# A change to a kernel

A Trainium2 kernel in raw Bass for eight cores. Each change is traced through the code before it is run; then its result is given, and at the end why.

## The inputs

From the reference program:

~~~python
kernel_name = 'mk_seq_postln_d1_jaxref_1024_4cdcf6'
def setup_inputs(seed: int = 0):
    np.random.seed(seed)
    _w = jnp.asarray
    def _L0_attn_setup():
        import jax, jax.numpy as jnp
        import numpy as np
        D_MODEL = 1024
        N_HEADS = 16
        def get_freqs(seq, n_dim):
            inv = 1.0 / 10000.0 ** (jnp.arange(0, n_dim, 2, dtype=jnp.float32) / n_dim)
            pos = jnp.arange(seq, dtype=jnp.float32)
            return pos[:, None] * inv[None, :]
        def rope(x, freq):
            xf = x.astype(jnp.float32)
            x1 = xf[..., 0::2]
            x2 = xf[..., 1::2]
            cos = jnp.cos(freq)[None, :, None, :]
            sin = jnp.sin(freq)[None, :, None, :]
            r1 = x1 * cos - x2 * sin
            r2 = x1 * sin + x2 * cos
            out = jnp.stack([r1, r2], axis=-1).reshape(x.shape)
            return out.astype(x.dtype)
        key = jax.random.key(seed)
        k1, k2, k3, k4, k5 = jax.random.split(key, 5)
        batch, seq = (2, 2048)
        x = jax.random.normal(k1, (batch, seq, D_MODEL), dtype=jnp.float16)
        scale = jnp.float16(0.02)
        qw = jax.random.normal(k2, (D_MODEL, D_MODEL), dtype=jnp.float16) * scale
        kw = jax.random.normal(k3, (D_MODEL, D_MODEL), dtype=jnp.float16) * scale
        vw = jax.random.normal(k4, (D_MODEL, D_MODEL), dtype=jnp.float16) * scale
        ow = jax.random.normal(k5, (D_MODEL, D_MODEL), dtype=jnp.float16) * scale
        return {'x': x, 'qw': qw, 'kw': kw, 'vw': vw, 'ow': ow}
    _L0_attn_in = _L0_attn_setup()
    def _L0_ffn_setup():
        import jax, jax.numpy as jnp
        import numpy as np
        H = 1024
        I = 4096
        E = 4
        LN_EPS = 1e-12
        def _layer_norm(x, gamma, beta, eps=LN_EPS):
            mu = jnp.mean(x, axis=-1, keepdims=True)
            var = jnp.mean(jnp.square(x - mu), axis=-1, keepdims=True)
            return (x - mu) * jax.lax.rsqrt(var + eps) * gamma + beta
        key = jax.random.key(seed)
        ks = jax.random.split(key, 8)
        B, S = (4, 512)
        scale = 0.02
        return {'hidden_states': jax.random.normal(ks[0], (B, S, H), jnp.float32), 'W_router': jax.random.normal(ks[1], (H, E), jnp.float32) * scale, 'W1': jax.random.normal(ks[2], (E, H, I), jnp.float32) * scale, 'b1': jax.random.normal(ks[3], (E, I), jnp.float32) * scale, 'Wo': jax.random.normal(ks[4], (I, H), jnp.float32) * scale, 'bo': jax.random.normal(ks[5], (H,), jnp.float32) * scale, 'ln_gamma': jnp.ones((H,), jnp.float32), 'ln_beta': jnp.zeros((H,), jnp.float32)}
    _L0_ffn_in = _L0_ffn_setup()
    _d = {
        "L0_attn_x": _L0_attn_in["x"],
        "L0_attn_qw": _L0_attn_in["qw"],
        "L0_attn_kw": _L0_attn_in["kw"],
        "L0_attn_vw": _L0_attn_in["vw"],
        "L0_attn_ow": _L0_attn_in["ow"],
        "L0_ffn_W_router": _L0_ffn_in["W_router"],
        "L0_ffn_W1": _L0_ffn_in["W1"],
        "L0_ffn_b1": _L0_ffn_in["b1"],
        "L0_ffn_Wo": _L0_ffn_in["Wo"],
        "L0_ffn_bo": _L0_ffn_in["bo"],
        "L0_ffn_ln_gamma": _L0_ffn_in["ln_gamma"],
        "L0_ffn_ln_beta": _L0_ffn_in["ln_beta"],
    }
    _x0 = _d["L0_attn_x"]
    _d["L0_attn_x"] = jax.random.normal(jax.random.fold_in(jax.random.key(seed), 1), (16, 2048, 1024), dtype=_x0.dtype)
    del _x0
    return _d
~~~

## The kernel

This version passes the check below. Parts that the changes do not touch are left out, as marked.

~~~python
import numpy as np
import concourse.bass as bass
import concourse.mybir as mybir
from concourse.bass_utils import run_bass_kernel_spmd
F32 = mybir.dt.float32
F16 = mybir.dt.float16
I32 = mybir.dt.int32
U8 = mybir.dt.uint8
AF = mybir.ActivationFunctionType
ALU = mybir.AluOpType
AX = mybir.AxisListType
D = 1024
S = 2048
# ... lines 14 to 16 left out
NH = 16
NCH = 8
TG = 512
NTG = S // TG
NP = NH // 2
NGR = NTG * NP
NE = 4
DFF = 4096
NIC = DFF // 128
# ... lines 26 to 29 left out
NBIG = 16
NSMALL = 3
NB = NBIG + NSMALL
NST = 2 * NBIG + NSMALL
# ... lines 34 to 40 left out
        self.nc, self.base, self.at, self.hi = nc, base, lo, hi
    def alloc(self, name, shape, dtype):
        per_part = int(np.prod(shape[1:])) * mybir.dt.size(dtype)
        h = self.nc.alloc_sbuf_tensor_at(name, list(shape), dtype, offset=self.base + self.at)
        self.at += (per_part + 31) // 32 * 32
        assert self.at <= self.hi, (name, self.at, self.hi)
        return h
def build():
# ... lines 49 to 64 left out
    sums_d = nc.dram_tensor("sums", [2, 1024], F32, kind="Internal").ap()
    rec_d = nc.dram_tensor("recs", [2, 1024], F32, kind="Internal").ap()
    gd_d = nc.dram_tensor("gd", [NST, 128, NIC, 2, 128], F16, kind="Internal").ap()
# ... lines 68 to 84 left out
    for name, v in parts:
        v = np.broadcast_to(np.asarray(v, np.float32), (128, np.asarray(v).shape[-1]))
        KO[name] = (sum(c.shape[1] for c in cols), v.shape[1])
# ... lines 88 to 94 left out
    RP = Region(nc, base, 0, FREE0)
    attc_s = RP.alloc("attc", [128, 640], F16)
    id16_s, id64_s, mskt_s, mskq_s, ones_s = (attc_s[:, 128 * i:128 * i + 128] for i in range(5))
    id32_s = RP.alloc("id32", [128, 128], F32)
    vec_s = RP.alloc("vecs", [128, 32], F32)
    eps5_s = RP.alloc("eps5", [128, 1], F32)
    eps12_s = RP.alloc("eps12", [128, 1], F32)
# ... lines 102 to 108 stand in the diff
    RA = Region(nc, base, FREE0, E0)
    qT_s = [RA.alloc(f"qT{p}", [128, S], F16) for p in range(NP)]
    kT_s = [RA.alloc(f"kT{p}", [128, S], F16) for p in range(NP)]
    vp_s = RA.alloc("vp", [128, 12 * 1040], F16)
# ... lines 113 to 121 left out
    xts_s += [RX.alloc(f"xts{i}", [128, NCH * TG], F16) for i in range(1, NTG)]
# ... lines 123 to 126 left out
    RE = Region(nc, base, E0, E1)
# ... lines 128 to 132 left out
    RE = Region(nc, base, E1, CAP)
    raw_s = [RE.alloc(f"raw{i}", [65, 1024], F32) for i in range(3)]
# ... lines 135 to 140 left out
    xrow_s = [RE.alloc(f"xrow{i}", [128, D], F16) for i in range(2)]
    z_s = [RE.alloc(f"z{i}", [128, D], F32) for i in range(2)]
# ... lines 143 to 189 left out
    RW = Region(nc, base, X0, X1)
    woh_s = RW.alloc("woh", [128, NIC * D], F16)
    wol_s = RW.alloc("wol", [128, NIC * D], F16)
    y_s = [RW.alloc(f"y{i}", [128, D], F32) for i in range(2)]
    sq16_s = RW.alloc("sq16", [128, D], F16)
    gt_s = [nc.alloc_sbuf_tensor_at(f"gt{i}", [128, NIC * 256], F16,
# ... lines 196 to 200 left out
    PA = nc.alloc_psum_tensor("PA", [128, 2048], F32)
    PB = nc.alloc_psum_tensor("PB", [128, 1024], F32)
    PC = nc.alloc_psum_tensor("PC", [128, 1024], F32)
    def sem(name):
        return nc.alloc_semaphore(name=f"sem_{name}")
# ... lines 206 to 208 left out
    d_ow, d_wv = sem("d_ow"), sem("d_wv")
    d_wqk = [sem(f"d_wqk{i}") for i in range(2)]
    d_ro = [sem(f"d_ro{i}") for i in range(2)]
    d_xrow = [sem(f"d_xrow{i}") for i in range(2)]
    d_su, d_sl, d_rs, d_bc = sem("d_su"), sem("d_sl"), sem("d_rs"), sem("d_bc")
    d_x1st = [sem(f"d_x1st{i}") for i in range(2)]
# ... lines 215 to 218 left out
    d_gst = [sem(f"d_gst{i}") for i in range(3)]
    d_gt = [[sem(f"d_gt{i}_{q}") for q in range(4)] for i in range(2)]
    d_tail, d_bo = sem("d_tail"), sem("d_bo")
    d_out = [sem(f"d_out{i}") for i in range(2)]
    k_eps = sem("k_eps")
    proj_t, rope_rd, rope_v = sem("proj_t"), sem("rope_rd"), sem("rope_v")
    vproj_t, vev_s, vf_k, vone_v = sem("vproj_t"), sem("vev_s"), sem("vf_k"), sem("vone_v")
    mx_t, mx_v, negc_v, crow_t, crow_k = (sem("mx_t"), sem("mx_v"), sem("negc_v"), sem("crow_t"),
                                          sem("crow_k"))
    sc_t, exp_s, hi_s, lo_p, pv_t = (
        sem("sc_t"), sem("exp_s"), sem("hi_s"), sem("lo_p"), sem("pv_t"))
    raw_k, rc_v, mul_p, ath_p, atl_p = (sem("raw_k"), sem("rc_v"), sem("mul_p"), sem("ath_p"),
                                        sem("atl_p"))
    ow_t, z_v, ms_s, var_v, rt_s, x1_v = (sem("ow_t"), sem("z_v"), sem("ms_s"), sem("var_v"),
                                          sem("rt_s"), sem("x1_v"))
    lg_v, oh_v, rank_t, bin_v, rh_v, id_t, id_v = (
        sem("lg_v"), sem("oh_v"), sem("rank_t"), sem("bin_v"), sem("rh_v"), sem("id_t"),
        sem("id_v"))
# ... lines 237 to 243 stand in the diff
        sem("ovar_v"), sem("ort_s"), sem("out_v"))
    from concourse.bass_core_rust import IndirectOffsetOnAxis
    def group(s, g):
        return s * NGR + g
    def n_units(g):
        return 4 * (g // NP) + 4
    def unit0(s, g):
        qg, p = g // NP, g % NP
        return s * 320 + NP * 2 * qg * (qg + 1) + p * n_units(g)
    def unit_cols(g, kt):
        return max(0, kt - 4 * (g // NP)) * 128
    def split(n):
        return n % 4 != 3
    def splits(n):
        return n + 1 - (n + 1) // 4
    def split_unit(a):
        return a // 3 * 4 + a % 3
    def v_tile(kt):
        k, v = (splits(kt) - 1, vp_s) if split(kt) else (kt // 4, vf_s)
# ... lines 263 to 284 stand in the diff
        return kc_s[:, o:o + n]
    def bin_tiles(b):
        return [2 * b, 2 * b + 1] if b < NBIG else [NBIG + b]
    def bin_cols(b):
        return (256 * b, 256) if b < NBIG else (256 * NBIG + 128 * (b - NBIG), 128)
    NG = NIC * NB
    def sync_prog(E):
# ... lines 292 to 397 left out
        for i in range(2):
            E.wait_ge(d_x1st[i], 16 * 8 * NSEQ)
        E.wait_ge(ow_t, 16 * NSEQ)
        E.wait_ge(z_v, 16 * NSEQ)
# ... lines 402 to 409 left out
        for t in range(NT):
            if t >= 4:
                E.wait_ge(lg_v, t - 3)
            E.dma_start(out=xr_s[t % 4][:],
# ... lines 414 to 431 stand in the diff
                            ).then_inc(d_gt[st % 2][q], 16)
        for k in range(NIC):
            if k < 2:
                E.wait_ge(sll_v, 2 * (NIC * 4 - 1 + k))
# ... lines 436 to 449 stand in the diff
            n = unit0(s, g) + kt
            if split(n):
                a = splits(n) - 1
                c0 = unit_cols(g, kt)
                E.wait_ge(exp_s, n + 1)
                E.wait_ge(hi_s, a + 1)
                if a >= 3:
                    E.wait_ge(pv_t, split_unit(a - 3) + 1)
                E.tensor_tensor(both(elo_s[a % 3])[:, :, c0:512], both(e32_s[a % 3])[:, :, c0:512],
                                both(ehi_s[a % 3])[:, :, c0:512], ALU.subtract).then_inc(lo_p, 1)
        def normalize(s, g, step):
            G, p = group(s, g), g % NP
            raw = raw_s[G % 3]
            if step == 0:
                E.wait_ge(d_bc, 16 * (G + 1))
                if G:
                    E.wait_ge(atl_p, G)
# ... lines 467 to 513 left out
        for ic in range(NIC):
# ... lines 515 to 520 left out
        E.dma_start(out=bo_s[:], in_=bo_d).then_inc(d_bo, 16)
# ... lines 522 to 529 left out
        for st in range(NST):
# ... lines 531 to 547 left out
    def tensor_prog(E):
        E.wait_ge(d_const, 16 * 2)
        def qk_task(s, qd, w, tg):
            u = s * 32 + qd * 8 + w * 4 + tg
            ps = PA[:, (u % 2) * 1024:(u % 2) * 1024 + 1024]
# ... lines 553 to 558 left out
            for dc in range(NCH):
                rhs = xts_s[tg][:, dc * TG:(dc + 1) * TG]
                for eo in range(2):
                    mm = E.matmul(ps[:, eo * 512:(eo + 1) * 512],
                                  wqk_s[qd % 2][w][:, dc * 256 + eo * 128:dc * 256 + eo * 128 + 128],
                                  rhs, start=(dc == 0), stop=(dc == NCH - 1))
            mm.then_inc(proj_t, 1)
        def v_task(s, half, tt):
            u = s * 32 + half * 16 + tt
            ps = PB[:, (u % 2) * 512:(u % 2) * 512 + 512]
            if tt == 0:
                E.wait_ge(d_wv, 16 * (2 * s + half + 1))
            if u >= 2:
                E.wait_ge(vev_s, u - 1)
            for dc in range(NCH):
                c = dc * TG + tt % 4 * 128
                mm = E.matmul(ps, xts_s[tt // 4][:, c:c + 128],
                              wv_s[:, dc * 512:(dc + 1) * 512],
# ... lines 577 to 599 stand in the diff
            if G:
                E.wait_ge(crow_k, 2 * G)
            for h in range(2):
                for j in range(4):
                    mm = E.matmul(PB[96:97, 512 * h + 128 * j:512 * h + 128 * j + 128],
                                  negc_s[:, 4 * h + j:4 * h + j + 1], id16_s,
                                  start=True, stop=True)
            mm.then_inc(crow_t, 1)
        def scores(s, g, kt):
            G, qg, p = group(s, g), g // NP, g % NP
            n = unit0(s, g) + kt
            c0 = unit_cols(g, kt)
            ps = PA[:, (n % 2) * 1024:(n % 2) * 1024 + 1024]
            if n >= 2:
                E.wait_ge(exp_s, n - 1)
                if split(n - 2):
                    E.wait_ge(hi_s, splits(n - 2))
            if kt == 0:
                E.wait_ge(crow_k, 2 * (G + 1))
            for h in range(2):
                r = slice(64 * h, 64 * h + 64)
                E.matmul(ps[:, h * 512 + c0:h * 512 + 512], kT_s[p][r, kt * 128:(kt + 1) * 128],
                         qT_s[p][r, qg * 512 + c0:qg * 512 + 512], start=True, stop=False,
                         tile_position=(64 * h, 0))
            for h in range(2):
                mm = E.matmul(ps[:, h * 512 + c0:h * 512 + 512], ones_s[64 * h:64 * h + 1, :],
                              crow_s[G % 3][64 * h:64 * h + 1, c0:512], start=False,
                              stop=(kt < 4 * qg), tile_position=(64 * h, 0))
            if kt >= 4 * qg:
                for h in range(2):
                    mm = E.matmul(ps[:, h * 512 + c0:h * 512 + c0 + 128], id64_s, mskt_s,
                                  start=False, stop=True)
            mm.then_inc(sc_t, 1)
        def values(s, g, kt):
# ... lines 634 to 636 left out
            if kt == 0 and G:
                E.wait_ge(raw_k, G)
            if split(n):
                a = splits(n) - 1
                E.wait_ge(hi_s, a + 1)
                parts = (ehi_s[a % 3], elo_s[a % 3])
            else:
                E.wait_ge(exp_s, n + 1)
                parts = (ef_s[n // 4 % 2],)
            for lo, src in enumerate(parts):
                if lo:
                    E.wait_ge(lo_p, splits(n))
                for h in range(2):
                    v0 = 65 * (2 * p + h)
                    mm = E.matmul(PB[0:65, h * 512 + c0:h * 512 + 512], v_tile(kt)[:, v0:v0 + 65],
# ... lines 652 to 659 stand in the diff
        def output_part(tt, ps, pairs):
            for c in pairs:
                for lo in range(2):
                    at = (atlo_s if lo else athi_s)[c][:, tt * 128:(tt + 1) * 128]
                    for jg in range(2):
                        mm = E.matmul(ps[:, jg * 512:(jg + 1) * 512], at,
# ... lines 666 to 699 stand in the diff
                E.wait_ge(raw_k, NGR * s)
            for qd in range(4):
                for w in range(2):
                    for tg in range(NTG):
# ... lines 704 to 707 left out
            E.wait_ge(vone_v, s + 1)
            for w in range(2):
                E.wait_ge(d_ro[w], 16 * 32 * (s + 1))
            for g in range(2):
# ... lines 712 to 732 stand in the diff
        E.matmul(PA[:, 0:128], tri_s[:, 0:128], ohh_s[:], start=True, stop=True)
        E.matmul(PA[:, 512:640], tri_s[:, 128:256], ohh_s[:], start=True,
                 stop=True).then_inc(rank_t, 1)
        E.wait_ge(rh_v, 1)
        for t in range(NT):
            mm = E.matmul(PB[:, 0:2 * NST], ohl_s[:, t * 128:(t + 1) * 128],
                          rh_s[:, t * 2 * NST:(t + 1) * 2 * NST],
                          start=(t == 0), stop=(t == NT - 1))
        mm.then_inc(id_t, 1)
        E.wait_ge(id_v, 1)
        def bin_transposes(b):
            for st in bin_tiles(b):
                PX = (PB, PC)[st % 2]
# ... lines 746 to 748 left out
                for c in range(NCH):
                    mm = E.transpose(PX[:, c * 128:(c + 1) * 128],
# ... lines 751 to 758 left out
        for ic in range(NIC):
# ... lines 760 to 762 left out
            for b in range(NB):
# ... lines 764 to 772 left out
                ps = PA[:, (G % 4) * 512:(G % 4) * 512 + n]
# ... lines 774 to 776 left out
                for dc in range(NCH):
# ... lines 778 to 781 left out
                    E.matmul(ps, wh, xh, start=(dc == 0), stop=False)
                    E.matmul(ps, wh, xl, start=False, stop=False)
                    mm = E.matmul(ps, wl, xh, start=False, stop=(dc == NCH - 1))
                mm.then_inc(ff_t, 1)
                low = E.get_value_cache()
                for k in range(16):
                    a = nc.lookup_mloc(w1t_s[ip][k]).addr + 254
                    E.free_register(low.lookup(off * 2 + a).val)
                E.free_register(low.lookup(off * 2).val)
# ... lines 791 to 817 stand in the diff
        def exps(s, g, kt):
            n = unit0(s, g) + kt
            c0 = unit_cols(g, kt)
            ps = both(PA[:, (n % 2) * 1024:(n % 2) * 1024 + 1024])[:, :, c0:512]
            E.wait_ge(sc_t, n + 1)
            if split(n):
                a = splits(n) - 1
                if a >= 3:
                    E.wait_ge(lo_p, a - 2)
                E.activation(both(e32_s[a % 3])[:, :, c0:512], ps, AF.Exp,
                             scale=SCALE).then_inc(exp_s, 1)
                if a >= 3:
                    E.wait_ge(pv_t, split_unit(a - 3) + 1)
                E.activation(both(ehi_s[a % 3])[:, :, c0:512], ps, AF.Exp,
                             scale=SCALE).then_inc(hi_s, 1)
            else:
                if n >= 8:
# ... lines 835 to 846 stand in the diff
            for h in range(2):
                E.activation(crow_s[G % 3][64 * h:64 * h + 1, :],
                             PB[96:97, 512 * h:512 * h + 512], AF.Copy).then_inc(crow_k, 1)
        def layer_norm(s, k, tt):
            t = s * 16 + k * 4 + tt
            E.wait_ge(z_v, t + 1)
            E.activation(sq16a_s[:], z_s[t % 2][:], AF.Square, accum_out=vec_s[:, 10:11])
            E.mul(vec_s[:, 1:2], vec_s[:, 8:9], 1.0 / D)
            E.drain()
            E.square(vec_s[:, 2:3], vec_s[:, 1:2]).then_inc(ms_s, 1)
            E.wait_ge(var_v, t + 1)
            E.activation(vec_s[:, 4:5], vec_s[:, 3:4], AF.Sqrt, bias=eps5_s[:]).then_inc(rt_s, 1)
        for s in range(NSEQ):
            if s > 0:
                E.wait_ge(pv_t, 320 * s)
            for half in range(2):
                for tt in range(16):
                    u = s * 32 + half * 16 + tt
                    E.wait_ge(vproj_t, u + 1)
                    home = v_tile(tt)[:, half * 520:half * 520 + 520].rearrange(
                        "p (h c) -> p h c", c=65)[:, :, 0:64]
                    ps = PB[:, (u % 2) * 512:(u % 2) * 512 + 512]
                    if split(tt):
                        E.activation(home, ps.rearrange("p (h c) -> p h c", c=64),
                                     AF.Copy).then_inc(vev_s, 1)
                    else:
                        st = vst_s[u // 4 % 2]
                        E.activation(st[:], ps, AF.Copy).then_inc(vev_s, 1)
                        E.wait_ge(vev_s, u + 1)
                        E.activation(home, st[:, :].rearrange("p (h c) -> p h c", c=64),
                                     AF.Copy).then_inc(vf_k, 1)
            E.wait_ge(rope_v, 32 * (s + 1))
            for w in range(2):
# ... lines 880 to 901 stand in the diff
            for dc in range(NCH):
                k = ic * 4 + dc // 2
                E.wait_ge(d_slab[k % 2], 16 * (k // 2 + 1))
                E.activation(w1t_s[ic % 2][2 * dc][:],
                             stage_s[k % 2][:, dc % 2 * 512:dc % 2 * 512 + 512],
                             AF.Copy).then_inc(slh_s, 1)
        def high_rows(b):
            for st in bin_tiles(b):
                PX = (PB, PC)[st % 2]
                E.wait_ge(tr_t, st + 1)
                E.activation(xh_all[:, :, st * 128:(st + 1) * 128],
                             PX[:, :].rearrange("p (d c) -> p d c", c=128),
                             AF.Copy).then_inc(trh_s, 1)
# ... lines 915 to 918 left out
        for ic in range(NIC):
# ... lines 920 to 945 left out
        for st in range(NST):
# ... lines 947 to 963 left out
    def route(E):
# ... lines 965 to 971 left out
        one = sm_s[:, 200:208]
# ... lines 973 to 986 left out
        E.tensor_tensor(te(ge_s), te(ge_s), per_e(kc("first")), ALU.mult)
# ... lines 988 to 1119 left out
        E.tensor_copy(a, PB[:, NST:2 * NST])
        E.drain()
        E.scalar_tensor_tensor(v, PB[:, 0:NST], 128.0, a, ALU.mult, ALU.add)
        E.drain()
        E.scalar_tensor_tensor(w, v, 0.0, kc("past"), ALU.is_equal, ALU.mult)
        E.tensor_scalar(a, v, 1.0, 0.0, ALU.subtract, ALU.max)
        E.drain()
        E.scalar_tensor_tensor(v, v, -1.0, w, ALU.add, ALU.add)
        E.tensor_copy(idg_s[:], a)
        E.drain()
        E.tensor_copy(ids_s[:], v)
        E.drain().then_inc(id_v, 1)
    def vector_prog(E):
# ... lines 1133 to 1138 stand in the diff
            cols = slice(tg * TG, (tg + 1) * TG)
            if qd == 0 and w == 0:
                E.wait_ge(d_cs[tg], 32 * (s + 1))
            E.wait_ge(proj_t, u + 1)
            E.tensor_tensor(both(rt1_s), ps, ccs_s[:, cols].unsqueeze(1).broadcast_to([128, 2, TG]),
                            ALU.mult)
            E.tensor_tensor(both(rt2_s), ps, sss_s[:, cols].unsqueeze(1).broadcast_to([128, 2, TG]),
                            ALU.mult).then_inc(rope_rd, 1)
# ... lines 1147 to 1150 left out
            E.tensor_tensor(ro_s[w][:, cols], rt1_s[:, 0:TG], rt2_s[:, TG:2 * TG], ALU.subtract)
            E.tensor_tensor(ro_s[w][:, S + tg * TG:S + (tg + 1) * TG], rt1_s[:, TG:2 * TG],
                            rt2_s[:, 0:TG], ALU.add).then_inc(rope_v, 1)
            E.drain()
# ... lines 1155 to 1200 stand in the diff
                    for tg in range(NTG):
                        rotate(s, qd, w, tg)
            E.wait_ge(vev_s, 32 * (s + 1))
            E.wait_ge(vf_k, 8 * (s + 1))
# ... lines 1205 to 1207 left out
            E.drain().then_inc(vone_v, 1)
            for w in range(2):
                E.wait_ge(d_ro[w], 16 * 32 * (s + 1))
            for g in range(2):
# ... lines 1212 to 1231 stand in the diff
                E.wait_ge(ff_t, (ic - 1) * NB)
            for dc in range(NCH):
                E.wait_ge(slh_s, ic * NCH + dc + 1)
                E.tensor_tensor(w1t_s[ic % 2][2 * dc + 1][:],
                                stage_s[(ic * 4 + dc // 2) % 2][:, dc % 2 * 512:dc % 2 * 512 + 512],
                                w1t_s[ic % 2][2 * dc][:], ALU.subtract).then_inc(sll_v, 1)
        def low_rows(b):
            for st in bin_tiles(b):
                PX = (PB, PC)[st % 2]
                E.wait_ge(trh_s, st + 1)
                E.tensor_tensor(xl_all[:, :, st * 128:(st + 1) * 128],
                                PX[:, :].rearrange("p (d c) -> p d c", c=128),
                                xh_all[:, :, st * 128:(st + 1) * 128],
                                ALU.subtract).then_inc(trl_v, 1)
        w1_low(0)
        low_rows(0)
        for ic in range(NIC):
# ... lines 1249 to 1268 left out
        bank = (PA[:, 0:1024], PA[:, 1024:2048], PB[:, :], PC[:, :])
        for st in range(NST):
# ... lines 1271 to 1273 left out
            E.scalar_tensor_tensor(y[:], bank[st % 4], 1.0, y[:], ALU.mult, ALU.add,
                                   accum_out=vec_s[:, 12:13]).then_inc(tz_v, 1)
# ... lines 1276 to 1367 left out
~~~

## The check

Each version is built for the chip and then run in the instruction-level simulator with its race detector on. The run must end, and the outputs must be finite and agree with the reference within bounds. A version can fail by a data race, a semaphore race, a deadlock, NaN or inf, wrong values, a read of memory that it has not written, or a refusal by the build. The simulator fills memory that was never written with NaN and refuses most reads of bytes that still belong to an earlier tile.

## Change 1, to the kernel above

~~~diff
--- before.py
+++ after.py
@@ -102,7 +102,7 @@
     idg_s = RP.alloc("idg", [128, NST], I32)
     ids_s = RP.alloc("ids", [128, NST], I32)
     bexp_s = RP.alloc("bexp", [128, NB], I32)
-    mxc_s = [RP.alloc(f"mxc{i}", [128, 32], F32) for i in range(2)]
+    mxc_s = [RP.alloc(f"mxc{i}", [128, 64], F32) for i in range(2)]
     negc_s = RP.alloc("negc", [128, 8], F16)
     sm_in = [RP.alloc(f"smin{i}", [128, 8], F32) for i in range(2)]
     sm_rc = [RP.alloc(f"smrc{i}", [128, 8], F32) for i in range(2)]
@@ -237,7 +237,7 @@
     tr_t, trh_s, trl_v = sem("tr_t"), sem("trh_s"), sem("trl_v")
     slh_s, sll_v, ff_t, gel_s, gh_s, gl_v = (sem("slh_s"), sem("sll_v"), sem("ff_t"),
                                              sem("gel_s"), sem("gh_s"), sem("gl_v"))
-    woh_k, wol_k, y_t = sem("woh_k"), sem("wol_k"), sem("y_t")
+    woh_k, wol_k, joint_t, y_t = sem("woh_k"), sem("wol_k"), sem("joint_t"), sem("y_t")
     xb_p, rb_p = sem("xb_p"), sem("rb_p")
     tz_v, tms_s, tvar_v, trt_s, ty_v, oms_s, ovar_v, ort_s, out_v = (
         sem("tz_v"), sem("tms_s"), sem("tvar_v"), sem("trt_s"), sem("ty_v"), sem("oms_s"),
@@ -263,22 +263,38 @@
         return v[:, k * 1040:(k + 1) * 1040]
     def both(t):
         return t[:, :].rearrange("p (h c) -> p h c", h=2)
+    def chunk(g, i):
+        return i - 4 if g % NP == 2 and g > NP and 4 <= i < 8 else None
     TASKS = [(g, k) for g in range(NGR) for k in range(n_units(g))]
-    def done_tasks(g, i):
-        qg, m = g // NP, g % NP * n_units(g) + i
-        return min(320, unit0(0, g) + i + 4 * qg + 8 + m // (8 * (qg + 1)))
-    def tasks(g, i):
-        return TASKS[done_tasks(g, i):done_tasks(g, i + 1)]
+    WHEN, LAST_AT, HALF = {}, {}, {}
+    taken = n_units(0) + n_units(1)
+    for g in range(NGR):
+        for i in range(n_units(g)):
+            m = unit0(0, g) + i + 1
+            goal = min(320, m + 4 * (g // NP) + (12 if g >= NP - 2 else 8)
+                       + (g % NP * n_units(g) + i + 1) // (8 * (g // NP + 1)))
+            WHEN[g, i] = TASKS[taken:min(goal, taken + 2)] if chunk(g, i) is None else []
+            taken += len(WHEN[g, i])
+            for a, k in WHEN[g, i]:
+                if k == n_units(a) - 1:
+                    LAST_AT[a] = m - 1
+                    assert m + 3 <= unit0(0, a)
+    assert taken == 320
+    def widths(g, k):
+        qg = g // NP
+        w = 512 if k % (qg + 1) < qg else 128 * (k // (qg + 1) + 1)
+        return [256, w - 256] if w > 256 else [w]
+    for g, k in TASKS:
+        HALF[g, k] = sum(len(widths(a, b)) for a, b in TASKS[:unit0(0, g) + k])
+    NHALF = HALF[TASKS[-1]] + 2
+    def half0(s, g, k):
+        return s * NHALF + HALF[g, k]
     def ready(g, i, after):
-        m = unit0(0, g) + i - after
-        if m < 0:
-            return []
-        gg, k = TASKS[m]
-        return [a for a, b in tasks(gg, k) if b == n_units(a) - 1]
-    def bursts(g):
-        if g == NGR - 1:
-            return NTG - 1
-        return g // NP - 1 if g % NP == 2 and g > NP else None
+        return [a for a, m in LAST_AT.items() if m == unit0(0, g) + i - after]
+    def next_unit(g, i):
+        return (g, i + 1) if i + 1 < n_units(g) else (g + 1, 0)
+    def units():
+        return [(g, i) for g in range(NGR) for i in range(n_units(g))]
     LAG = 3
     def kc(name):
         o, n = KO[name]
@@ -414,18 +430,27 @@
                         in_=x1f_d[t * 128:(t + 1) * 128, :]).then_inc(d_xr[t % 4], 16)
         for k in range(2, NIC * 4):
             w1_load(k)
+        def g_joint(q):
+            last = (8 * q + 7) * NB + 1
+            for i in range(3):
+                E.wait_ge(d_gst[i], 16 * ((last - i) // 3 + 1))
+            if q < 2:
+                E.wait_ge(ff_t, NG if q else (NIC - 1) * NB)
+            else:
+                E.wait_ge(joint_t, q - 1)
+            for st in range(4):
+                E.dma_start(out=gt_s[q % 2][:, st * 2048:(st + 1) * 2048],
+                            in_=gd_d[st, :, 8 * q:8 * q + 8].rearrange("p a h c -> p (a h c)")
+                            ).then_inc(d_gt[q % 2][st], 16)
         def g_load(st):
             b = st // 2 if st < 2 * NBIG else st - NBIG
             last = (NIC - 1) * NB + b
             for i in range(3):
-                n = (last - i) // 3 + 1
-                E.wait_ge(d_gst[i], 16 * n)
-            if st == 0:
-                E.wait_ge(ff_t, (NIC - 1) * NB)
-            elif st == 1:
-                E.wait_ge(ff_t, NG)
+                E.wait_ge(d_gst[i], 16 * ((last - i) // 3 + 1))
+            if st == 4:
+                E.wait_ge(joint_t, 3)
             else:
-                E.wait_ge(y_t, st - 1)
+                E.wait_ge(y_t, max(4, st - 1))
             for q in range(4):
                 E.dma_start(out=gt_s[st % 2][:, q * 2048:(q + 1) * 2048],
                             in_=gd_d[st, :, 8 * q:8 * q + 8].rearrange("p a h c -> p (a h c)")
@@ -436,14 +461,12 @@
             else:
                 E.wait_ge(wol_k, k - 1)
             E.dma_start(out=stage_s[k % 2][:], in_=wo_d[k]).then_inc(d_slab[k % 2], 16)
-            if k == 1:
-                g_load(0)
-            elif k == 16:
-                g_load(1)
+            if k in (1, 7, 15, 27):
+                g_joint((1, 7, 15, 27).index(k))
         E.wait_ge(wol_k, NIC)
         for dst, srcp in ((gam_s, gam_d), (bet_s, bet_d)):
             E.dma_start(out=dst[:], in_=srcp).then_inc(d_tail, 16)
-        for st in range(2, NST):
+        for st in range(4, NST):
             g_load(st)
     def pool_prog(E):
         def lows(s, g, kt):
@@ -577,23 +600,25 @@
                               start=(dc == 0), stop=(dc == NCH - 1))
             mm.then_inc(vproj_t, 1)
         def max_task(s, g, k):
-            G, qg, p = group(s, g), g // NP, g % NP
+            qg, p = g // NP, g % NP
             j, ch = k // (qg + 1), k % (qg + 1)
-            n = unit0(s, g) + k
             q0 = qg * 512 + j * 128
-            w = 512 if ch < qg else 128 * (j + 1)
-            if n:
-                E.wait_ge(mx_v, n)
-            for h in range(2):
-                r = slice(64 * h, 64 * h + 64)
-                mm = E.matmul(PC[:, h * 512:h * 512 + w], qT_s[p][r, q0:q0 + 128],
-                              kT_s[p][r, ch * 512:ch * 512 + w], start=True, stop=(ch < qg),
-                              tile_position=(64 * h, 0))
-            if ch == qg:
+            for half, w in enumerate(widths(g, k)):
+                n = half0(s, g, k) + half
+                b0, k0 = n % 2 * 512, ch * 512 + half * 256
+                if n >= 2:
+                    E.wait_ge(mx_v, n - 1)
+                masked = ch == qg and j // 2 == half
                 for h in range(2):
-                    mm = E.matmul(PC[:, h * 512 + 128 * j:h * 512 + 128 * j + 128], id64_s,
-                                  mskq_s, start=False, stop=True)
-            mm.then_inc(mx_t, 1)
+                    r = slice(64 * h, 64 * h + 64)
+                    mm = E.matmul(PC[:, b0 + h * 256:b0 + h * 256 + w], qT_s[p][r, q0:q0 + 128],
+                                  kT_s[p][r, k0:k0 + w], start=True, stop=not masked,
+                                  tile_position=(64 * h, 0))
+                if masked:
+                    for h in range(2):
+                        c = b0 + h * 256 + j % 2 * 128
+                        mm = E.matmul(PC[:, c:c + 128], id64_s, mskq_s, start=False, stop=True)
+                mm.then_inc(mx_t, 1)
         def shift_rows(s, g):
             G = group(s, g)
             E.wait_ge(negc_v, G + 1)
@@ -652,8 +677,8 @@
                                   src[:, h * 512 + c0:h * 512 + 512], start=(kt == 0 and lo == 0),
                                   stop=(kt == n_units(g) - 1))
             mm.then_inc(pv_t, 1)
-        def values_back(s, g, i, first):
-            while i < LAG and g > first:
+        def values_back(s, g, i):
+            while i < LAG and g > 0:
                 g, i = g - 1, i + n_units(g - 1)
             if i >= LAG:
                 values(s, g, i - LAG)
@@ -666,34 +691,30 @@
                                       ow_s[:, c * D + jg * 512:c * D + (jg + 1) * 512],
                                       start=(c == 0 and lo == 0), stop=(c == NP - 1 and lo == 1))
             return mm
-        def output_rows(s, g, k, first):
-            last = unit0(s, g) + n_units(g)
-            t = s * 16 + 4 * k
-            early = NP if k < NTG - 1 else NP - 3
-            E.wait_ge(atl_p, group(s, NP * k) + early)
-            E.wait_ge(d_ow, 16 * (s + 1))
-            E.wait_ge(mx_v, s * 320 + done_tasks(g, n_units(g)))
-            mm = output_part(0, PC, range(early))
-            if k < NTG - 1:
-                mm.then_inc(ow_t, 1)
-            for i in range(n_units(g), n_units(g) + LAG):
-                values_back(s, g, i, first)
-            E.wait_ge(exp_s, last)
-            E.wait_ge(hi_s, splits(last - 1))
-            if k < NTG - 1:
-                output_part(1, PA[:, 0:1024], range(NP)).then_inc(ow_t, 1)
-                output_part(2, PA[:, 1024:2048], range(NP)).then_inc(ow_t, 1)
-                E.wait_ge(z_v, t + 1)
-                output_part(3, PC, range(NP)).then_inc(ow_t, 1)
-                E.wait_ge(z_v, t + 3)
+        def output_chunk(s, k, tt):
+            t = s * 16 + 4 * k + tt
+            if tt == 0:
+                E.wait_ge(atl_p, group(s, NP * k) + NP)
+                E.wait_ge(d_ow, 16 * (s + 1))
             else:
-                output_part(1, PA[:, 0:1024], range(early))
-                output_part(2, PA[:, 1024:2048], range(early))
-                E.wait_ge(raw_k, group(s, g) + 1)
-                output_part(3, PB, range(early))
-                E.wait_ge(atl_p, group(s, g) + 1)
-                for tt, ps in enumerate((PC[:, :], PA[:, 0:1024], PA[:, 1024:2048], PB[:, :])):
-                    output_part(tt, ps, range(early, NP)).then_inc(ow_t, 1)
+                E.wait_ge(z_v, t)
+            output_part(tt, PC, range(NP)).then_inc(ow_t, 1)
+        def output_rows(s):
+            early = NP - 3
+            E.wait_ge(atl_p, group(s, NGR - NP) + early)
+            E.wait_ge(mx_v, (s + 1) * NHALF)
+            output_part(0, PC, range(early))
+            for i in range(n_units(NGR - 1), n_units(NGR - 1) + LAG):
+                values_back(s, NGR - 1, i)
+            E.wait_ge(exp_s, 320 * (s + 1))
+            E.wait_ge(hi_s, splits(320 * (s + 1) - 1))
+            output_part(1, PA[:, 0:1024], range(early))
+            output_part(2, PA[:, 1024:2048], range(early))
+            E.wait_ge(raw_k, NGR * (s + 1))
+            output_part(3, PB, range(early))
+            E.wait_ge(atl_p, NGR * (s + 1))
+            for tt, ps in enumerate((PC[:, :], PA[:, 0:1024], PA[:, 1024:2048], PB[:, :])):
+                output_part(tt, ps, range(early, NP)).then_inc(ow_t, 1)
         for s in range(NSEQ):
             if s > 0:
                 E.wait_ge(z_v, 16 * s)
@@ -712,21 +733,19 @@
                 for k in range(n_units(g)):
                     max_task(s, g, k)
                 shift_rows(s, g)
-            first = 0
-            for g in range(NGR):
-                nu = n_units(g)
-                for i in range(nu):
-                    scores(s, g, i)
-                    for a in ready(g, i, 2):
-                        shift_rows(s, a)
-                    values_back(s, g, i, first)
-                    if g == first and i == 0 and g:
-                        E.wait_ge(z_v, s * 16 + 4 * bursts(g - 1) + 4)
-                    for a, k in tasks(g, i):
-                        max_task(s, a, k)
-                if bursts(g) is not None:
-                    output_rows(s, g, bursts(g), first)
-                    first = g + 1
+            for g, i in units():
+                scores(s, g, i)
+                for a in ready(g, i, 2):
+                    shift_rows(s, a)
+                values_back(s, g, i)
+                if chunk(g, i) is not None:
+                    E.wait_ge(mx_v, max(half0(s, a, k) + len(widths(a, k)) for a, k in WHEN[g, 3]))
+                    output_chunk(s, g // NP - 1, chunk(g, i))
+                if i >= 4 and chunk(g, i - 1) == 3 or i == 0 and g and chunk(g - 1, n_units(g - 1) - 1) == 3:
+                    E.wait_ge(z_v, s * 16 + 4 * ((g if i else g - 1) // NP))
+                for a, k in WHEN[g, i]:
+                    max_task(s, a, k)
+            output_rows(s)
         E.wait_ge(oh_v, 1)
         E.wait_ge(z_v, 16 * NSEQ)
         E.wait_ge(d_rc, 64)
@@ -791,27 +810,36 @@
                 E.free_register(r)
         E.wait_ge(gel_s, NG)
         bank = (PA[:, 0:1024], PA[:, 1024:2048], PB[:, :], PC[:, :])
-        for st in range(NST):
-            ps, g = bank[st % 4], gt_s[st % 2]
-            if st >= 4:
-                E.wait_ge(tz_v, st - 3)
+        def second(ps, g, ic):
+            gh, gl = g[:, 0:128], g[:, 128:256]
+            for j in (0, 512):
+                E.matmul(ps[:, j:j + 512], gh, woh_s[:, ic * D + j:ic * D + j + 512],
+                         start=(ic == 0), stop=False)
+            for j in (0, 512):
+                E.matmul(ps[:, j:j + 512], gh, wol_s[:, ic * D + j:ic * D + j + 512],
+                         start=False, stop=False)
+            for j in (0, 512):
+                mm = E.matmul(ps[:, j:j + 512], gl, woh_s[:, ic * D + j:ic * D + j + 512],
+                              start=False, stop=(ic == NIC - 1))
+            return mm
+        for ic in range(NIC):
+            E.wait_ge(woh_k, ic + 1)
+            E.wait_ge(wol_k, ic + 1)
+            for st in range(4):
+                if ic % 8 == 0:
+                    E.wait_ge(d_gt[ic // 8 % 2][st], 16 * (ic // 16 + 1))
+                at = st * 2048 + ic % 8 * 256
+                mm = second(bank[st], gt_s[ic // 8 % 2][:, at:at + 256], ic)
+                if ic == NIC - 1:
+                    mm.then_inc(y_t, 1)
+            if ic % 8 == 7 and ic < NIC - 1:
+                mm.then_inc(joint_t, 1)
+        for st in range(4, NST):
+            E.wait_ge(tz_v, st - 3)
             for ic in range(NIC):
                 if ic % 8 == 0:
                     E.wait_ge(d_gt[st % 2][ic // 8], 16 * (st // 2 + 1))
-                if st == 0:
-                    E.wait_ge(woh_k, ic + 1)
-                    E.wait_ge(wol_k, ic + 1)
-                gh = g[:, ic * 256:ic * 256 + 128]
-                gl = g[:, ic * 256 + 128:ic * 256 + 256]
-                for j in (0, 512):
-                    E.matmul(ps[:, j:j + 512], gh, woh_s[:, ic * D + j:ic * D + j + 512],
-                             start=(ic == 0), stop=False)
-                for j in (0, 512):
-                    E.matmul(ps[:, j:j + 512], gh, wol_s[:, ic * D + j:ic * D + j + 512],
-                             start=False, stop=False)
-                for j in (0, 512):
-                    mm = E.matmul(ps[:, j:j + 512], gl, woh_s[:, ic * D + j:ic * D + j + 512],
-                                  start=False, stop=(ic == NIC - 1))
+                mm = second(bank[st % 4], gt_s[st % 2][:, ic * 256:ic * 256 + 256], ic)
             mm.then_inc(y_t, 1)
     def scalar_prog(E):
         E.wait_ge(k_eps, 1)
@@ -835,12 +863,6 @@
                     E.wait_ge(pv_t, n - 7)
                 E.activation(both(ef_s[n // 4 % 2])[:, :, c0:512], ps, AF.Exp,
                              scale=SCALE).then_inc(exp_s, 1)
-        def result_out(s, g):
-            G = group(s, g)
-            E.wait_ge(pv_t, unit0(s, g) + n_units(g))
-            if G >= 3:
-                E.wait_ge(mul_p, G - 2)
-            E.activation(raw_s[G % 3][:], PB[0:65, :], AF.Copy).then_inc(raw_k, 1)
         def shift_out(s, g):
             G = group(s, g)
             E.wait_ge(crow_t, G + 1)
@@ -880,22 +902,15 @@
                 E.wait_ge(d_ro[w], 16 * 32 * (s + 1))
             shift_out(s, 0)
             shift_out(s, 1)
-            first = 0
-            for g in range(NGR):
-                nu = n_units(g)
-                for i in range(nu):
-                    exps(s, g, i)
-                    if g == first and g and i == 0:
-                        layer_norm(s, bursts(g - 1), 3)
-                    for a in ready(g, i, 3):
-                        shift_out(s, a)
-                    if i == LAG - 1 and g > first:
-                        result_out(s, g - 1)
-                if bursts(g) is not None:
-                    result_out(s, g)
-                    first = g + 1
-                    for tt in range(3 if g < NGR - 1 else 4):
-                        layer_norm(s, bursts(g), tt)
+            for g, i in units():
+                exps(s, g, i)
+                for a in ready(g, i, 3):
+                    shift_out(s, a)
+                for a, b in ((g, i - 1), (g - 1, n_units(g - 1) - 1))[i == 0:(i == 0) + 1]:
+                    if a >= 0 and chunk(a, b) is not None:
+                        layer_norm(s, a // NP - 1, chunk(a, b))
+            for tt in range(4):
+                layer_norm(s, NTG - 1, tt)
         def w1_high(ic):
             if ic >= 2:
                 E.wait_ge(ff_t, (ic - 1) * NB)
@@ -1133,6 +1148,9 @@
         E.memset(eps5_s[:], LN_EPS_OUT)
         E.memset(eps12_s[:], LN_EPS_IN).then_inc(k_eps, 1)
         E.wait_ge(d_const, 16 * 2)
+        for i in range(2):
+            E.memset(mxc_s[i][:], -3.0e38)
+        E.drain()
         def rotate(s, qd, w, tg):
             u = s * 32 + qd * 8 + w * 4 + tg
             ps = both(PA[:, (u % 2) * 1024:(u % 2) * 1024 + 1024])
@@ -1155,46 +1173,57 @@
         def max_part(s, g, k):
             qg = g // NP
             j, ch = k // (qg + 1), k % (qg + 1)
-            w = 512 if ch < qg else 128 * (j + 1)
-            n = unit0(s, g) + k
-            E.wait_ge(mx_t, n + 1)
-            E.tensor_reduce(mxc_s[g % 2][:].rearrange("p (h j c) -> p h j c", h=2, j=4)[:, :, j, ch],
-                            both(PC)[:, :, 0:w], AX.X, ALU.max).then_inc(mx_v, 1)
+            for half, w in enumerate(widths(g, k)):
+                n = half0(s, g, k) + half
+                c = half + (2 + 2 * ch if ch < qg else 0)
+                E.wait_ge(mx_t, n + 1)
+                E.tensor_reduce(
+                    mxc_s[g % 2][:].rearrange("p (h j c) -> p h j c", h=2, j=4)[:, :, j, c],
+                    PC[:, n % 2 * 512:n % 2 * 512 + 512].rearrange("p (h c) -> p h c", h=2)[:, :, 0:w],
+                    AX.X, ALU.max).then_inc(mx_v, 1)
         def max_all(s, g):
             G = group(s, g)
             E.drain()
             if G:
                 E.wait_ge(crow_t, G)
             E.tensor_reduce(negc_s[:].rearrange("p (h j) -> p h j", h=2),
-                            mxc_s[g % 2][:].rearrange("p (h j c) -> p h j c", h=2, j=4)[:, :, :, 0:g // NP + 1],
+                            mxc_s[g % 2][:].rearrange("p (h j c) -> p h j c", h=2, j=4)
+                            [:, :, :, 0:2 * (g // NP) + 2],
                             AX.X, ALU.max, negate=True).then_inc(negc_v, 1)
             E.drain()
+        def result_out(s, g):
+            G = group(s, g)
+            E.wait_ge(pv_t, unit0(s, g) + n_units(g))
+            if G >= 3:
+                E.wait_ge(mul_p, G - 2)
+            E.tensor_copy(raw_s[G % 3][:], PB[0:65, :]).then_inc(raw_k, 1)
         def reciprocals(s, g):
             G = group(s, g)
             E.wait_ge(d_sl, 16 * (G + 1))
             if G >= 2:
                 E.wait_ge(d_rs, 16 * (G - 1))
             E.reciprocal(sm_rc[G % 2][:], sm_in[G % 2][:]).then_inc(rc_v, 1)
-        def residual_norm(s, k):
-            for tt in range(4):
-                t = s * 16 + k * 4 + tt
-                z = z_s[t % 2]
-                ps = (PC[:, :], PA[:, 0:1024], PA[:, 1024:2048], PC[:, :] if k < NTG - 1 else PB[:, :])[tt]
-                E.wait_ge(ow_t, t + 1)
-                E.wait_ge(d_xrow[t % 2], 16 * (t // 2 + 1))
-                if t >= 2:
-                    E.wait_ge(d_x1st[t % 2], 16 * (t // 2))
-                E.scalar_tensor_tensor(z[:], ps, 1.0, xrow_s[t % 2][:], ALU.mult, ALU.add,
-                                       accum_out=vec_s[:, 8:9]).then_inc(z_v, 1)
-                E.wait_ge(ms_s, t + 1)
-                E.scalar_tensor_tensor(vec_s[:, 3:4], vec_s[:, 10:11], 1.0 / D, vec_s[:, 2:3],
-                                       ALU.mult, ALU.subtract).then_inc(var_v, 1)
-                E.drain()
-                E.wait_ge(rt_s, t + 1)
-                E.reciprocal(vec_s[:, 5:6], vec_s[:, 4:5])
-                E.drain()
-                E.tensor_scalar(z[:], z[:], vec_s[:, 1:2], vec_s[:, 5:6], ALU.subtract,
-                                ALU.mult).then_inc(x1_v, 1)
+        def residual(s, k, tt, ps):
+            t = s * 16 + k * 4 + tt
+            z = z_s[t % 2]
+            E.wait_ge(ow_t, t + 1)
+            E.wait_ge(d_xrow[t % 2], 16 * (t // 2 + 1))
+            if t >= 2:
+                E.wait_ge(d_x1st[t % 2], 16 * (t // 2))
+            E.scalar_tensor_tensor(z[:], ps, 1.0, xrow_s[t % 2][:], ALU.mult, ALU.add,
+                                   accum_out=vec_s[:, 8:9]).then_inc(z_v, 1)
+        def norm(s, k, tt):
+            t = s * 16 + k * 4 + tt
+            z = z_s[t % 2]
+            E.wait_ge(ms_s, t + 1)
+            E.scalar_tensor_tensor(vec_s[:, 3:4], vec_s[:, 10:11], 1.0 / D, vec_s[:, 2:3],
+                                   ALU.mult, ALU.subtract).then_inc(var_v, 1)
+            E.drain()
+            E.wait_ge(rt_s, t + 1)
+            E.reciprocal(vec_s[:, 5:6], vec_s[:, 4:5])
+            E.drain()
+            E.tensor_scalar(z[:], z[:], vec_s[:, 1:2], vec_s[:, 5:6], ALU.subtract,
+                            ALU.mult).then_inc(x1_v, 1)
         for s in range(NSEQ):
             for qd in range(4):
                 for w in range(2):
@@ -1212,20 +1241,26 @@
                 for k in range(n_units(g)):
                     max_part(s, g, k)
                 max_all(s, g)
-            for g in range(NGR):
-                nu = n_units(g)
-                for i in range(nu):
-                    for a, k in tasks(g, i):
-                        max_part(s, a, k)
-                        if k == n_units(a) - 1:
-                            max_all(s, a)
-                    if i == 0 and g >= 2:
-                        reciprocals(s, g - 2)
-                if g == NGR - 1:
-                    reciprocals(s, g - 1)
-                    reciprocals(s, g)
-                if bursts(g) is not None:
-                    residual_norm(s, bursts(g))
+            for g, i in units():
+                if i == LAG - 1 and g:
+                    result_out(s, g - 1)
+                for a, k in WHEN[g, i]:
+                    max_part(s, a, k)
+                    if k == n_units(a) - 1:
+                        max_all(s, a)
+                for a, b in ((g, i - 1), (g - 1, n_units(g - 1) - 1))[i == 0:(i == 0) + 1]:
+                    if a >= 0 and chunk(a, b) is not None:
+                        norm(s, a // NP - 1, chunk(a, b))
+                if chunk(g, i) is not None:
+                    residual(s, g // NP - 1, chunk(g, i), PC[:, :])
+                if i == 0 and g >= 2:
+                    reciprocals(s, g - 2)
+            result_out(s, NGR - 1)
+            reciprocals(s, NGR - 2)
+            reciprocals(s, NGR - 1)
+            for tt, ps in enumerate((PC[:, :], PA[:, 0:1024], PA[:, 1024:2048], PB[:, :])):
+                residual(s, NTG - 1, tt, ps)
+                norm(s, NTG - 1, tt)
         route(E)
         def w1_low(ic):
             if ic >= 2:
~~~

### Trace

1. Hunks in order.
 - `mxc_s` grows to 64 columns; `joint_t` is new.
 - `tasks`/`bursts` give way to `WHEN`, `LAST_AT`, `HALF`, `widths` and `chunk`.
 - Sync: `g_joint` loads eight-ic slices of tiles 0..3 into `gt_s`; `g_load` starts at st=4.
 - PE: `max_task` works in halves and alternates PC banks by `n % 2`; `output_chunk` puts output rows into units 4..7; `output_rows` remains only for the last quarter; the second FFN matmul runs four tiles jointly.
 - ScalarE: `result_out` leaves; layer norms follow chunks.
 - VectorE: `mxc_s` memset, half reductions, `result_out`, and `residual` split from `norm`.

2. `mxc_s`: view 2×4×8 = 64. With qg=3, ch=2, half=1, `c = 1+2+4 = 7`, in range. The diagonal uses slots 0 and 1; for j<2 slot 1 is never written by a reduction and keeps the memset's -3.0e38. The reduction over `0:2*qg+2` therefore reads only written bytes. The memset is followed by a drain. Closed.

3. Schedule: `taken` starts at 8. At (0,0) the goal is 1+0+8+0 = 9, one task. At (10,3), m=52: 52+4+12+20//16 = 69, against 68 one unit earlier, so `WHEN[10,3]` is not empty and `max(...)` has an argument. At (18,3) the goal is 124+8+12+1 = 145; at (26,3) it is 228+12+12+1 = 253. The four empty chunk units at g=10 cut the lead from 17 to 13, while an eight-unit group needs 11 for `m + 3 <= unit0(0, a)`. At g=18 it is 21 to 17 against 15, at g=26 25 to 21 against 19. For group 8, T=40 is reached at m=27, and 30 <= 32. The asserts hold.

4. Shift order: `shift_rows` comes at `LAST_AT`+2 and `shift_out` at +3, that is unit m+2, before unit0(a) by the assert. The `crow_k` wait in `scores` is met. VectorE has already finished unit m-1's `max_all`, so no cycle appears.

5. VectorE `result_out(g-1)` at unit (g,2) waits for `pv_t`. PE's `values_back` at (g,2) gives kt = n-1 of g-1 before its max tasks. `values(g,0)` at (g,3) then waits `raw_k` G. The `mul_p` G-2 wait needs group g-4, whose reciprocals were issued at (g-2,0). The copy reads fp32 PSUM partitions 0..64 into SBUF, legal for VectorE. Does it meet `shift_rows` in PB? That row is partition 96, another quadrant, which the Trainium skill's PSUM page allows. Closed.

6. Chunks: at (10,4) PE waits for the last task of `WHEN[10,3]` in `mx_v`, so PC has been read. For tt>0 it waits `z_v >= t`, the previous residual's read. After tt=3 it waits `z_v >= 16s + 4*qg` before max tasks reuse PC; for g=10 that is 4. VectorE's `norm(t)` precedes `residual(t+1)`, so the `vec_s` columns and `z_s` follow the previous order. `atl_p` >= 8 at (10,4) depends on Pool's normalize placement, in lines left out; no conclusion follows there.

7. Joint FFN: q=0 takes `gt_s[0]` after `ff_t` 31*NB, q=1 `gt_s[1]` after NG. q=2 waits `joint_t` 1 (ic 7), q=3 waits 2 (ic 15), and st=4 waits 3 (ic 23), when slot 0 is free. st=5 waits `y_t` 4, st=6 waits 5. `d_gt` values: ic 0 wants 16, ic 16 wants 32, st=4 and st=5 want 48; two joint loads plus one give 48. The slice is 8·2·128 = 2048 columns, four fill 8192. `last = (8q+7)*NB+1` covers bins 0 and 1. PE ic 7 needs slabs 0..7, loaded before k=15 waits on `joint_t` 1; ic 15 needs 0..15, loaded before k=27. The stall on `ff_t` NG moves from k=16 to k=7; whether a conversion before NG needs slab 8 lies in lines left out. The accumulators for st 0..3 occupy eight separate banks.

8. Last quarter: `output_rows` waits `mx_v` for all halves, `exp_s` 320(s+1) and `raw_k` before using PC, PA and PB. The dropped `d_ow` wait was taken by the first chunk of the same s. Closed.

9. `max_task` halves: `b0 = n % 2 * 512`, output `PC[:, b0 + h*256 : ...]`. PC is two banks of 512 fp32. At n=0, h=0 writes columns 0..127 and h=1 columns 256..383 of bank 0. At a later even n with w=256 they write 0..255 and 256..511, still bank 0. At the last task n is odd or even, yet h=0 and h=1 always share a bank. The removed code used `h * 512`, one bank per h.

10. Does sharing matter? The matmuls carry `tile_position=(64 * h, 0)`, so they are row tiles 0 and 64 of the array, all 128 output partitions. The Trainium skill's PSUM page says different row tiles may not access one bank at the same time and that software must synchronise them. Between h=0 and h=1 no wait stands; the `mx_v` wait precedes both and `mx_t` follows both. PE start order is not a separation, because the tensor page says such tiles run concurrently. Every half task has this pair.

11. Second effect: h=1's `start=True` clears the written bits of the whole bank, h=0's included. The masked `start=False` for h=0 then overwrites its scores with the mask: 0 for allowed keys, very negative otherwise. This value only enters the softmax shift, which cancels between numerator and sum. Scores have a standard deviation near 0.1 after SCALE, so a shift of 0 keeps exponentials small. By the numbers alone, outputs would stay finite and close.

12. VectorE and PE stay apart by bank: half n waits `mx_v >= n-1`, so half n-2 has been read and only the other bank is under reduction. No cross-engine fault there.

13. Forecast: scheduling, counts and slots close on the printed lines. One standing fault is the unsynchronised pair of row tiles in one PC bank, present from the first max task on; the bit clearing beside it is numerically harmless. A PSUM bank conflict is the expected first failure, with a pass nearly as likely should the detector order TensorE writes by queue.

Verdict before the run: it fails with a data race (chance of passing: 48 in 100).

### Result

The version failed with a data race.

~~~text
PsumBankConflict: PSUM bank conflict (core 0): PE WRITE(PC) and the earlier PE WRITE(PC) both use PSUM bank 6, partitions 0-31, and nothing orders them: the earlier instruction is PE instruction #769 and engine PE is only synchronized with PE instructions through #768. PSUM collision: two Tensor Engine matmuls from different row tiles (stationary operands at SBUF partitions 0 and 64, tiling mode 64x128) write the same PSUM bank quadrant (partitions 0-127 and 0-127) without ordering. The PE array runs different row tiles of one tiling mode concurrently; on trn2 this is NRT error 1004 (PSUM_COLLISION) at 4 or more fp32 columns per matmul and silently wrong sums at 1-2 columns.
Prior Instruction I-6973 :  PE Matmult out=[dt.float32@PC_set:[[1024, 128], [1, 128]]] in=[dt.float16@kT0_66_set:[[2048, 64], [1, 128]], dt.float16@qT0_58_set:[[2048, 64], [1, 128]]] start_tensor_calc=True stop_tensor_calc=False tile_size=(64, 128) tile_position=(0, 0) 
Current Instruction I-6974 :  PE Matmult out=[dt.float32@PC_set+256:[[1024, 128], [1, 128]]] in=[dt.float16@kT0_66_set+131072:[[2048, 64], [1, 128]], dt.float16@qT0_58_set+131072:[[2048, 64], [1, 128]]] start_tensor_calc=True stop_tensor_calc=False tile_size=(64, 128) tile_position=(64, 0) 
~~~

## Trying a fix

Step 10 found this: #769 and #770 are I-6973 and I-6974, h=0 and h=1 of the first half task, both in bank 6. The repair makes a half one head in bank `half`, keeping two alternating buffers; the old column halves would need an extra PE stall.

~~~diff
--- before.py
+++ after.py
@@ -284,5 +284,5 @@
         qg = g // NP
         w = 512 if k % (qg + 1) < qg else 128 * (k // (qg + 1) + 1)
-        return [256, w - 256] if w > 256 else [w]
+        return [w, w]
     for g, k in TASKS:
         HALF[g, k] = sum(len(widths(a, b)) for a, b in TASKS[:unit0(0, g) + k])
@@ -606,17 +606,15 @@
             for half, w in enumerate(widths(g, k)):
                 n = half0(s, g, k) + half
-                b0, k0 = n % 2 * 512, ch * 512 + half * 256
+                b0, k0 = half * 512, ch * 512
                 if n >= 2:
                     E.wait_ge(mx_v, n - 1)
-                masked = ch == qg and j // 2 == half
-                for h in range(2):
-                    r = slice(64 * h, 64 * h + 64)
-                    mm = E.matmul(PC[:, b0 + h * 256:b0 + h * 256 + w], qT_s[p][r, q0:q0 + 128],
-                                  kT_s[p][r, k0:k0 + w], start=True, stop=not masked,
-                                  tile_position=(64 * h, 0))
+                masked = ch == qg
+                r = slice(64 * half, 64 * half + 64)
+                mm = E.matmul(PC[:, b0:b0 + w], qT_s[p][r, q0:q0 + 128],
+                              kT_s[p][r, k0:k0 + w], start=True, stop=not masked,
+                              tile_position=(64 * half, 0))
                 if masked:
-                    for h in range(2):
-                        c = b0 + h * 256 + j % 2 * 128
-                        mm = E.matmul(PC[:, c:c + 128], id64_s, mskq_s, start=False, stop=True)
+                    c = b0 + j * 128
+                    mm = E.matmul(PC[:, c:c + 128], id64_s, mskq_s, start=False, stop=True)
                 mm.then_inc(mx_t, 1)
         def shift_rows(s, g):
@@ -1176,9 +1174,9 @@
             for half, w in enumerate(widths(g, k)):
                 n = half0(s, g, k) + half
-                c = half + (2 + 2 * ch if ch < qg else 0)
+                c = half * 32 + j * 8 + ch
                 E.wait_ge(mx_t, n + 1)
                 E.tensor_reduce(
-                    mxc_s[g % 2][:].rearrange("p (h j c) -> p h j c", h=2, j=4)[:, :, j, c],
-                    PC[:, n % 2 * 512:n % 2 * 512 + 512].rearrange("p (h c) -> p h c", h=2)[:, :, 0:w],
+                    mxc_s[g % 2][:, c:c + 1],
+                    PC[:, half * 512:half * 512 + w],
                     AX.X, ALU.max).then_inc(mx_v, 1)
         def max_all(s, g):
@@ -1189,5 +1187,5 @@
             E.tensor_reduce(negc_s[:].rearrange("p (h j) -> p h j", h=2),
                             mxc_s[g % 2][:].rearrange("p (h j c) -> p h j c", h=2, j=4)
-                            [:, :, :, 0:2 * (g // NP) + 2],
+                            [:, :, :, 0:g // NP + 1],
                             AX.X, ALU.max, negate=True).then_inc(negc_v, 1)
             E.drain()
~~~

Each bank now receives one row tile, and its next write waits for `mx_v` to cover half n-2, the previous read of that bank. Both engines count two halves per task, 640 per sequence. No head clears the other's bits, and `max_all` reads only the qg+1 slots written for its group. The remaining risk is a hidden fault in left-out lines: Pool's normalize placement, the x row loads, or slab 8 being needed before `ff_t` reaches NG. Chance of passing: 77 in 100.

The patched version passed the check.

The pass confirms one bank per head, and the chunks and joint loads ran with it; the patched version was not run on a chip. The patch cures the fault and keeps the alternation between banks. It gives up the column halves, and `widths` now splits narrow tasks too. The memset of `mxc_s` no longer supplies any slot that is read. "Each bank now receives one row tile" holds for the score matmuls: the mask and output matmuls, which name no row tile, still write the same banks, as they did before the change. "#769 and #770": the message numbers only the earlier instruction, #769; #770 is inferred. The forecast's remaining risks were guesses at left-out lines.

## Why change 1 failed

The deciding rule is in the message and in the Trainium skill's PSUM page: different row tiles may not access one bank at once, and software must synchronise them. Disjoint columns do not help, and queue order is not enough. Before the change, `PC[:, h * 512:h * 512 + w]` gave each head its own bank. A chip would be harmed: page and message both give error 1004 at four or more fp32 columns, and these matmuls write 128 or more.

The trace in hindsight. Steps 9 and 10 decided it. Step 13 left open that the detector might "order TensorE writes by queue"; the message settles that it does not for row tiles.

Step 11's second fault, the bank-wide bit clear by head 1's `start=True`, follows the skill page. Its mask values and the 0.1 deviation rest on left-out constants and SCALE, and its harmlessness was not run. The patched version lacks it, since each head has its own bank. Steps 6 and 7 rightly stopped at left-out lines. The patched version keeps the chunks and the joint loads and passed, so neither brings a fault that the check finds.

To carry over. When a change repacks the outputs of matmuls that use different `tile_position` rows, work out each output's PSUM bank and its 32-partition quadrants. Two row tiles of one tiling mode that write one bank and quadrant need synchronisation between them, even on disjoint columns and one queue.
